# Blocked, double-buffered counting of destinations per pair of chunks, and an early share of the edge-payload moves on the Pool queue

A Trainium2 kernel in raw Bass, reviewed for correctness before it was run.

## The reference

~~~python
import numpy as np
import jax
import jax.numpy as jnp
def _softmax(x, axis=-1):
    return jax.nn.softmax(x, axis=axis)
def _gelu(x):
    return jax.nn.gelu(x, approximate=True)
def _silu(x):
    return jax.nn.silu(x)
def _sigmoid(x):
    return jax.nn.sigmoid(x)
def _layernorm(x, axis=-1, eps=1e-05):
    m = jnp.mean(x, axis=axis, keepdims=True)
    v = jnp.var(x, axis=axis, keepdims=True)
    return (x - m) / jnp.sqrt(v + eps)
def _scatter_add(tgt, idx, src, axis=0):
    return tgt.at[idx].add(src)
def _segment_sum(src, seg, n):
    return jax.ops.segment_sum(src, seg, n)
kernel_name = 'mk_gnn_preln_d4_gnn_r32_33dd9b'
def setup_inputs(seed: int=0):
    np.random.seed(seed)
    _w = jnp.asarray
    def _rec_inputs():
        import jax
        import jax.numpy as jnp
        _gk = jax.random.key(seed)
        x = -0.000202 + 1 * jax.random.normal(jax.random.fold_in(_gk, 1), (3125, 64), jnp.float32)
        _s = jax.random.randint(jax.random.fold_in(_gk, 2), (50000,), 0, 3125, jnp.int32)
        _d = jax.random.randint(jax.random.fold_in(_gk, 3), (50000,), 0, 3125, jnp.int32)
        _loop = jnp.arange(3125, dtype=jnp.int32)
        src = jnp.concatenate([_s, _d, _loop])
        dst = jnp.concatenate([_d, _s, _loop])
        _o = jnp.argsort(dst, stable=True)
        src = src[_o]
        dst = dst[_o]
        edge_attr_16 = 0.000196303 + 1.00016 * jax.random.normal(jax.random.fold_in(_gk, 11), (103125, 16), jnp.float32)
        edge_attr_32 = 0.000189758 + 1.00013 * jax.random.normal(jax.random.fold_in(_gk, 12), (103125, 32), jnp.float32)
        return (x, src, dst, edge_attr_16, edge_attr_32)
    x, src, dst, edge_attr_16, edge_attr_32 = _rec_inputs()
    def _L0_gnn_setup():
        import jax, jax.numpy as jnp
        import numpy as np
        N_NODES = 3125
        N_EDGES = 50000
        IN_CH = 64
        OUT_CH = 64
        EDGE_DIM = 16
        key = jax.random.key(seed)
        ks = jax.random.split(key, 8)
        x = jax.random.normal(ks[0], (N_NODES, IN_CH), dtype=jnp.float32)
        edge_index = jax.random.randint(ks[1], (2, N_EDGES), 0, N_NODES, dtype=jnp.int64)
        edge_attr = jax.random.normal(ks[2], (N_EDGES, EDGE_DIM), dtype=jnp.float32)
        W_l = jax.random.normal(ks[3], (IN_CH, OUT_CH), dtype=jnp.float32) / np.sqrt(IN_CH)
        b_l = jnp.zeros((OUT_CH,), dtype=jnp.float32)
        W_r = jax.random.normal(ks[4], (IN_CH, OUT_CH), dtype=jnp.float32) / np.sqrt(IN_CH)
        W_e = jax.random.normal(ks[5], (EDGE_DIM, OUT_CH), dtype=jnp.float32) / np.sqrt(EDGE_DIM)
        b_e = jax.random.normal(ks[6], (OUT_CH,), dtype=jnp.float32) * 0.01
        return {'x': x, 'edge_index': edge_index, 'edge_attr': edge_attr, 'W_l': W_l, 'b_l': b_l, 'W_r': W_r, 'W_e': W_e, 'b_e': b_e}
    _L0_gnn_all = _L0_gnn_setup()
    _L0_gnn_in = {k: v for k, v in _L0_gnn_all.items() if k in ('W_l', 'b_l', 'W_r', 'W_e', 'b_e')}
    del _L0_gnn_all
    def _L1_gnn_setup():
        import jax, jax.numpy as jnp
        import numpy as np
        N_NODES = 3125
        N_EDGES = 50000
        IN_CH = 64
        OUT_CH = 64
        key = jax.random.key(seed)
        k_x, k_e, k_w, k_b = jax.random.split(key, 4)
        x = jax.random.normal(k_x, (N_NODES, IN_CH), dtype=jnp.float32)
        edge_index = jax.random.randint(k_e, (2, N_EDGES), 0, N_NODES, dtype=jnp.int64)
        limit = float(np.sqrt(6.0 / (IN_CH + OUT_CH)))
        W = jax.random.uniform(k_w, (IN_CH, OUT_CH), dtype=jnp.float32, minval=-limit, maxval=limit)
        b = jnp.zeros((OUT_CH,), dtype=jnp.float32)
        return {'x': x, 'edge_index': edge_index, 'W': W, 'b': b}
    _L1_gnn_all = _L1_gnn_setup()
    _L1_gnn_in = {k: v for k, v in _L1_gnn_all.items() if k in ('W', 'b')}
    del _L1_gnn_all
    def _L2_gnn_setup():
        import jax, jax.numpy as jnp
        import numpy as np
        N_NODES = 50000
        N_EDGES = 25000
        N_FEAT = 64
        N_LAYERS = 3
        key = jax.random.key(seed)
        k1, k2, k3 = jax.random.split(key, 3)
        x = jax.random.normal(k1, (N_NODES, N_FEAT), dtype=jnp.float32)
        edge_index = jax.random.randint(k2, (2, N_EDGES), 0, N_NODES, dtype=jnp.int64)
        bound = 1.0 / np.sqrt(N_FEAT)
        weights = jax.random.uniform(k3, (N_LAYERS, N_FEAT, N_FEAT), dtype=jnp.float32, minval=-bound, maxval=bound)
        return {'x': x, 'edge_index': edge_index, 'weights': weights}
    _L2_gnn_all = _L2_gnn_setup()
    _L2_gnn_in = {k: v for k, v in _L2_gnn_all.items() if k in ('weights',)}
    del _L2_gnn_all
    def _L3_gnn_setup():
        import jax, jax.numpy as jnp
        import numpy as np
        N_NODES = 3125
        N_EDGES = 50000
        NODE_F = 64
        EDGE_F = 32
        BN_EPS = 1e-05
        key = jax.random.key(seed)
        ks = jax.random.split(key, 8)
        in_dim = 2 * NODE_F + EDGE_F
        scale = 1.0 / np.sqrt(in_dim)
        return {'node_attrs': jax.random.normal(ks[0], (N_NODES, NODE_F), jnp.float32), 'edge_index': jax.random.randint(ks[1], (2, N_EDGES), 0, N_NODES, jnp.int64), 'edge_attrs': jax.random.normal(ks[2], (N_EDGES, EDGE_F), jnp.float32), 'W_f': jax.random.normal(ks[3], (in_dim, NODE_F), jnp.float32) * scale, 'b_f': jnp.zeros((NODE_F,), jnp.float32), 'W_s': jax.random.normal(ks[4], (in_dim, NODE_F), jnp.float32) * scale, 'b_s': jnp.zeros((NODE_F,), jnp.float32), 'gamma': jnp.ones((NODE_F,), jnp.float32), 'beta': jnp.zeros((NODE_F,), jnp.float32)}
    _L3_gnn_all = _L3_gnn_setup()
    _L3_gnn_in = {k: v for k, v in _L3_gnn_all.items() if k in ('W_f', 'b_f', 'W_s', 'b_s', 'gamma', 'beta')}
    del _L3_gnn_all
    return {'x': x, 'src': src, 'dst': dst, 'edge_attr_16': edge_attr_16, 'edge_attr_32': edge_attr_32, 'L0_gnn_W_l': _L0_gnn_in['W_l'], 'L0_gnn_b_l': _L0_gnn_in['b_l'], 'L0_gnn_W_r': _L0_gnn_in['W_r'], 'L0_gnn_W_e': _L0_gnn_in['W_e'], 'L0_gnn_b_e': _L0_gnn_in['b_e'], 'L1_gnn_W': _L1_gnn_in['W'], 'L1_gnn_b': _L1_gnn_in['b'], 'L2_gnn_weights': _L2_gnn_in['weights'], 'L3_gnn_W_f': _L3_gnn_in['W_f'], 'L3_gnn_b_f': _L3_gnn_in['b_f'], 'L3_gnn_W_s': _L3_gnn_in['W_s'], 'L3_gnn_b_s': _L3_gnn_in['b_s'], 'L3_gnn_gamma': _L3_gnn_in['gamma'], 'L3_gnn_beta': _L3_gnn_in['beta']}
def reference(x, src, dst, edge_attr_16, edge_attr_32, L0_gnn_W_l, L0_gnn_b_l, L0_gnn_W_r, L0_gnn_W_e, L0_gnn_b_e, L1_gnn_W, L1_gnn_b, L2_gnn_weights, L3_gnn_W_f, L3_gnn_b_f, L3_gnn_W_s, L3_gnn_b_s, L3_gnn_gamma, L3_gnn_beta):
    import jax
    import jax.numpy as jnp
    def _L0_gnn_ref(x, edge_index, edge_attr, W_l, b_l, W_r, W_e, b_e):
        import jax, jax.numpy as jnp
        import numpy as np
        N_NODES = 3125
        N_EDGES = 50000
        IN_CH = 64
        OUT_CH = 64
        EDGE_DIM = 16
        N = x.shape[0]
        row, col = (edge_index[0], edge_index[1])
        x_j = x[row]
        agg = jax.ops.segment_sum(x_j, col, num_segments=N)
        cnt = jax.ops.segment_sum(jnp.ones((row.shape[0],), x.dtype), col, num_segments=N)
        mean = agg / jnp.maximum(cnt, 1.0)[:, None]
        out = mean @ W_l + b_l + x @ W_r
        e = edge_attr @ W_e + b_e
        out = out + jnp.zeros_like(out).at[col].set(e)
        return out
    def _L1_gnn_ref(x, edge_index, W, b):
        import jax, jax.numpy as jnp
        import numpy as np
        N_NODES = 3125
        N_EDGES = 50000
        IN_CH = 64
        OUT_CH = 64
        N = x.shape[0]
        loop = jnp.arange(N, dtype=edge_index.dtype)
        src = jnp.concatenate([edge_index[0], loop])
        dst = jnp.concatenate([edge_index[1], loop])
        ew = jnp.ones(src.shape[0], dtype=x.dtype)
        deg = jax.ops.segment_sum(ew, dst, num_segments=N)
        dinv = jnp.where(deg > 0, jax.lax.rsqrt(deg), jnp.zeros_like(deg))
        norm = dinv[src] * dinv[dst]
        h = x @ W
        msg = h[src] * norm[:, None]
        out = jax.ops.segment_sum(msg, dst, num_segments=N)
        return out + b
    def _L2_gnn_ref(x, edge_index, weights):
        import jax, jax.numpy as jnp
        import numpy as np
        N_NODES = 50000
        N_EDGES = 25000
        N_FEAT = 64
        N_LAYERS = 3
        n = x.shape[0]
        self_idx = jnp.arange(n, dtype=edge_index.dtype)
        src = jnp.concatenate([edge_index[0], self_idx])
        dst = jnp.concatenate([edge_index[1], self_idx])
        deg = jax.ops.segment_sum(jnp.ones(src.shape[0], dtype=x.dtype), dst, num_segments=n)
        inv_deg = (1.0 / jnp.maximum(deg, 1.0))[:, None]
        for l in range(weights.shape[0]):
            agg = jax.ops.segment_sum(x[src], dst, num_segments=n) * inv_deg
            x = agg @ weights[l].T
        return x
    def _L3_gnn_ref(node_attrs, edge_index, edge_attrs, W_f, b_f, W_s, b_s, gamma, beta):
        import jax, jax.numpy as jnp
        import numpy as np
        N_NODES = 3125
        N_EDGES = 50000
        NODE_F = 64
        EDGE_F = 32
        BN_EPS = 1e-05
        source, target = (edge_index[0], edge_index[1])
        x_i = node_attrs[source]
        x_j = node_attrs[target]
        z = jnp.concatenate([x_i, x_j, edge_attrs], axis=-1)
        h = jax.nn.sigmoid(z @ W_f + b_f) * jax.nn.softplus(z @ W_s + b_s)
        message = jax.ops.segment_sum(h, source, num_segments=node_attrs.shape[0])
        mean = jnp.mean(message, axis=0)
        var = jnp.mean((message - mean) ** 2, axis=0)
        normed = (message - mean) * jax.lax.rsqrt(var + BN_EPS) * gamma + beta
        return node_attrs + normed
    edge_index = jnp.stack([src, dst])
    h = jnp.maximum(_layernorm(x, axis=-1), 0.0)
    x = x + _L0_gnn_ref(h, edge_index, edge_attr_16, L0_gnn_W_l, L0_gnn_b_l, L0_gnn_W_r, L0_gnn_W_e, L0_gnn_b_e)
    h = jnp.maximum(_layernorm(x, axis=-1), 0.0)
    x = x + _L1_gnn_ref(h, edge_index, L1_gnn_W, L1_gnn_b)
    h = jnp.maximum(_layernorm(x, axis=-1), 0.0)
    x = x + _L2_gnn_ref(h, edge_index, L2_gnn_weights)
    h = jnp.maximum(_layernorm(x, axis=-1), 0.0)
    x = x + _L3_gnn_ref(h, edge_index, edge_attr_32, L3_gnn_W_f, L3_gnn_b_f, L3_gnn_W_s, L3_gnn_b_s, L3_gnn_gamma, L3_gnn_beta)
    return x
_drawn_inputs = setup_inputs
def setup_inputs(seed=0):
    import zlib
    import numpy as np
    out = dict(_drawn_inputs(seed))
    spreads = {'L0_gnn_b_l': (0.0, 0.1),
     'L1_gnn_b': (0.0, 0.1),
     'L3_gnn_b_f': (0.0, 0.8),
     'L3_gnn_b_s': (0.0, 0.8),
     'L3_gnn_gamma': (1.0, 0.2),
     'L3_gnn_beta': (0.0, 0.275)}
    factors = {'L0_gnn_b_e': 8.0}
    for name, (base, spread) in spreads.items():
        noise = np.random.default_rng([zlib.crc32(name.encode()), seed]).standard_normal(out[name].shape)
        drawn = base * np.exp(spread * noise) if base else spread * noise
        out[name] = jnp.asarray(drawn.astype(out[name].dtype))
    for name, factor in factors.items():
        out[name] = (out[name] * factor).astype(out[name].dtype)
    return out
~~~

## The kernel before

This version passed the check below.

Parts that the change does not touch are left out, as marked.

~~~python
import concourse.bass as bass
from concourse import mybir
from concourse.bass import ds
from contextlib import ExitStack
N_NODES = 3125
FEAT = 64
N_EDGES = 103125
P = 128
TILES = -(-N_NODES // P)
NPAD = TILES * P
LAST = N_NODES - (TILES - 1) * P
CHUNKS = -(-N_EDGES // (8 * P)) * 8
PAIRS = CHUNKS // 2
QUADS = CHUNKS // 4
QPR = 2
QUAD_ROWS = QUADS // QPR
EDGE_F = 32
EDGE_D = 16
LAYERS = 5
GROUPS = -(-TILES // 4)
ECAT = EDGE_D + 2
PAD = 4095
WIN = 64
WINDOWS = NPAD // WIN
MOV = TILES * WIN
SPAN = 512
SPANS = (N_EDGES + TILES * (SPAN - 1)) // SPAN
TABLE = SPANS * SPAN
PAYLOAD = EDGE_F + 2
MOVED = -(-N_EDGES // P)
BATCH = 13
FILL = 8
ARENA = 18600
def gnn_program(nc, x, src_cols, dst_cols, dst_rows, e16, e32, sage_wl, sage_bl, sage_wr, sage_we,
                sage_be, gcn_w, gcn_b, mean_wt, wf, bf_, ws, bs_, gamma, beta, out):
    f32, bf16, i32, i16 = mybir.dt.float32, mybir.dt.bfloat16, mybir.dt.int32, mybir.dt.int16
    ALU, ACT, AX = mybir.AluOpType, mybir.ActivationFunctionType, mybir.AxisListType
    table_e = nc.dram_tensor("table_e", [TABLE + P, PAYLOAD], f32, kind="Internal").ap()
    table_q = nc.dram_tensor("table_q", [NPAD, 2 * FEAT], f32, kind="Internal").ap()
    with ExitStack() as ctx:
        def sb(name, shape, dt):
            return ctx.enter_context(nc.sbuf_tensor(name, shape, dt))
        def sem(name):
            return ctx.enter_context(nc.semaphore(name))
        adj = sb("adj", [P, TILES * NPAD], bf16)
        arena = sb("arena", [P, ARENA], bf16)
        A3 = adj[:, :].rearrange("p (k d) -> p k d", k=TILES)
        def views(base, wanted, limit):
            found, at = {}, 0
            for name, words, dt in wanted:
                v = base[:, at:at + 2 * words]
                found[name] = v if dt == bf16 else v.bitcast(dt)
                at += 2 * words
            assert at <= limit, at
            return found
        B = views(arena, [("iota", MOV // 2, i16), ("key_lo", CHUNKS, f32), ("key_mv", CHUNKS, f32),
                          ("oh_lo", 2 * P, bf16), ("oh_mv", 2 * MOV, bf16), ("edge_at", CHUNKS, i32),
                          ("ends", CHUNKS, i16), ("payload", 2 * BATCH * PAYLOAD, f32), ("moving", 2 * BATCH, i32),
                          ("wgrid", 3 * WINDOWS, f32), ("iota_f", P, f32),
                          ("lo_base", P, f32), ("lo_far", 2 * P, bf16)], ARENA)
        E = views(B["oh_mv"], [("tmp_i", P, i32), ("bounds", 8, f32), ("row", 5 * WINDOWS, f32),
                               ("fill", FILL * PAYLOAD, f32), ("before", P, f32)], 4 * MOV)
        tmp_i, bounds = E["tmp_i"], E["bounds"]
        row = E["row"][0:1, :].rearrange("p (k w) -> p k w", k=5)
        wgrid = B["wgrid"].rearrange("p (k w) -> p k w", k=3)
        payload = B["payload"].rearrange("p (b c w) -> p b c w", b=2, c=BATCH)
        ends = B["ends"].rearrange("p (c w) -> p c w", w=2)
        oh_lo = B["oh_lo"].rearrange("p (s n) -> p s n", s=4)
        oh_mv = B["oh_mv"].rearrange("p (s n) -> p s n", s=4)
        lo_far = B["lo_far"].rearrange("p (s n) -> p s n", s=4)
        S = views(adj, [("src_i", CHUNKS, i32), ("dst_i", CHUNKS, i32), ("ka", CHUNKS, i32), ("kb", CHUNKS, i32),
                        ("quad_dst", QPR * 512, i32), ("dlo", CHUNKS, f32), ("dhi", CHUNKS, i32),
                        ("oh_dhi", CHUNKS * TILES // 2, bf16), ("oh_dlo", 8 * P // 2, bf16),
                        ("seen", PAIRS * TILES // 2, bf16), ("seen_at", PAIRS * TILES, f32),
                        ("rows", TILES * 256, i32), ("pair_no", PAIRS, i32), ("edge_no", 256, i32),
                        ("node_no", TILES, i32), ("tile_no", TILES, i32), ("win_i", 3 * WINDOWS, i32),
                        ("hit", QPR * 2 * WINDOWS, f32)], TILES * NPAD)
        hit = S["hit"].rearrange("p (q a w) -> p q a w", q=QPR, a=2)
        R = views(S["seen"], [("tile_f", CHUNKS, f32), ("rank", CHUNKS, f32), ("mine", CHUNKS, f32),
                              ("at", CHUNKS, f32), ("counts", TILES, f32), ("spans", TILES, f32),
                              ("spans_i", TILES, i32), ("base", TILES, f32), ("upto", TILES, f32),
                              ("dump_i", 1, i32), ("dump", 1, f32)], PAIRS * TILES)
        oh_tile = S["seen_at"].bitcast(bf16).rearrange("p (t c) -> p t c", t=TILES)
        L = views(arena, [("x", TILES * FEAT, f32), ("h", TILES * FEAT, f32), ("t", TILES * FEAT, f32),
                          ("y12", TILES * FEAT, bf16), ("y3", TILES * 33, bf16),
                          ("t12", 1024, f32), ("t3", 1024, f32)], ARENA)
        xs, hs, ts = (L[k].rearrange("p (t f) -> p t f", f=FEAT) for k in ("x", "h", "t"))
        y12 = L["y12"].rearrange("p (t f) -> p t f", f=2 * FEAT)
# ... lines 89 to 91 left out
        M = views(adj, [("p3", TILES * 3 * FEAT, bf16), ("pf", TILES * 2 * FEAT, f32), ("lane", P, f32),
                        ("lane_i", P, i32), ("pay", 4 * 4 * PAYLOAD, f32), ("now", 16, i32), ("gq", 2 * 512, f32),
                        ("oh", 4 * 256, bf16), ("oht", 2 * 256, bf16), ("et", 4 * P, f32), ("w_edge", 2 * P, f32), ("z", 2 * 512, f32),
                        ("ab", 2 * 512, f32), ("ln", 2 * 512, f32), ("gate", 2 * 256, f32), ("val", 2 * 256, f32),
                        ("hm", 256, f32), ("m1", 256, bf16), ("m2", 256, bf16), ("m3", 256, bf16),
                        ("msg", TILES * FEAT, f32), ("pq", 2 * 128, f32), ("zeros", 256, bf16),
                        ("span_no", SPANS, i32), ("is_upto", SPANS * TILES, f32), ("tile_f", SPANS, f32),
                        ("tile_of", SPANS, i32)], TILES * NPAD)
        w_edge = M["w_edge"][0:2 * PAYLOAD, :]
        ident = sb("ident", [P, P], f32)
# ... lines 102 to 124 left out
        ps = ctx.enter_context(nc.psum_tensor("ps", [P, 8 * 512], f32))
# ... lines 126 to 173 left out
        def _(sp):
            nonlocal n_weights
            sp.dma_start(S["dst_i"], dst_cols).then_inc(s_in, 16)
            sp.dma_start(S["src_i"], src_cols).then_inc(s_in, 16)
            sp.dma_start(S["quad_dst"][0:QUAD_ROWS, :],
# ... lines 179 to 181 left out
            sp.dma_start(table_e[0:TABLE, :].rearrange("(p n r) w -> p n (r w)", p=P, r=FILL),
                         E["fill"].unsqueeze(1).broadcast_to([P, reps, FILL * PAYLOAD])).then_inc(s_fill, 16)
            sp.wait_ge(s_wz, 1)
            w_list = [sage_wl, gcn_w] + [mean_wt[64 * l:64 * (l + 1), :] for l in range(3)]
# ... lines 186 to 196 left out
            for to, of in moves:
                sp.dma_start(to, of).then_inc(s_w, 16)
            n_weights = len(moves)
            e32_chunks = e32.rearrange("(c p) w -> p c w", p=P)
            for b in range(2):
                sp.dma_start(payload[:, b, :, 0:EDGE_F], e32_chunks[:, BATCH * b:BATCH * (b + 1), :]).then_inc(s_e32[b], 16)
            with sp.Fori(1, MOVED // (2 * BATCH)) as i:
                for b in range(2):
                    sp.wait_ge(s_moved[b], i * (16 * BATCH))
                    sp.dma_start(payload[:, b, :, 0:EDGE_F],
                                 e32_chunks[:, ds(i * (2 * BATCH) + BATCH * b, BATCH), :]).then_inc(s_e32[b], 16)
            sp.wait_ge(s_adj, WINDOWS + 2)
            for b in range(2):
                sp.wait_ge(s_moved[b], 16 * BATCH * (MOVED // (2 * BATCH)))
            sp.dma_start(xs, x.rearrange("(t p) f -> p t f", p=P)).then_inc(s_x, 16)
            sp.wait_ge(s_wb0, 1)
            for c in range(2):
                for k, w in enumerate((wf, ws)):
                    sp.dma_start(w_edge[PAYLOAD * c:PAYLOAD * c + EDGE_F, P * c + FEAT * k:P * c + FEAT * (k + 1)],
                                 w[2 * FEAT:2 * FEAT + EDGE_F, :]).then_inc(s_wb, 16)
            for t in range(TILES):
                sp.wait_ge(s_catU, GROUPS + t + 1)
# ... lines 219 to 221 left out
            def load(i, k):
                sp.wait_ge(s_tr, i * 4 + (k + 1))
                sp.wait_ge(s_now, i * 4 + (k + 1))
                sp.dma_start(pay(k), groups[ds(i * (4 * P) + P * k, P), :]).then_inc(s_pay[k], 16)
            with sp.Fori(0, SPANS // 4) as i:
                for k in range(4):
                    load(i, k)
# ... lines 229 to 233 left out
            sp.dma_start(out[full:N_NODES, :], xs[0:LAST, TILES - 1, :]).then_inc(s_out, 16)
            sp.wait_ge(s_out, 32)
        @block.gpsimd
        def _(pool):
            g = nc.gpsimd
            g.iota(tmp_i[:], pattern=[[1, P]], base=0, channel_multiplier=-1)
            g.iota(B["iota"], pattern=[[1, MOV]], base=0, channel_multiplier=0)
            g.iota(S["win_i"][:, 0:WINDOWS], pattern=[[WIN, WINDOWS]], base=0, channel_multiplier=0)
            g.iota(S["win_i"][:, WINDOWS:2 * WINDOWS], pattern=[[WIN, WINDOWS]], base=WIN, channel_multiplier=0)
            g.iota(S["win_i"][:, 2 * WINDOWS:3 * WINDOWS], pattern=[[P, WINDOWS]], base=0, channel_multiplier=0)
            g.iota(pnum_i[:, 0:QPR], pattern=[[1, QPR]], base=1, channel_multiplier=QPR)
            g.iota(pnum_i[:, QPR:2 * QPR], pattern=[[-1, QPR]], base=QUADS, channel_multiplier=-QPR)
            g.iota(S["tile_no"], pattern=[[1, TILES]], base=0, channel_multiplier=0)
            g.iota(S["node_no"], pattern=[[P, TILES]], base=0, channel_multiplier=1)
            g.iota(R["dump_i"], pattern=[[1, 1]], base=TABLE, channel_multiplier=1)
            g.iota(S["edge_no"], pattern=[[1, 256]], base=1, channel_multiplier=0)
            g.iota(S["pair_no"], pattern=[[1, PAIRS]], base=1, channel_multiplier=0).then_inc(s_const, 1)
            pool.wait_ge(s_lp, 1)
            pair_rows = dst_rows.rearrange("(r a) e -> r (a e)", a=2)
            for t in range(TILES):
                g.indirect_dma_start(out=S["rows"][:, 256 * t:256 * (t + 1)], out_offset=None, in_=pair_rows,
                                     in_offset=bass.IndirectOffsetOnAxis(ap=gat_i[:, t:t + 1], axis=0)
                                     ).then_inc(s_rows, 16)
            pool.wait_ge(s_gat, 1)
            for t in range(TILES):
                g.indirect_dma_start(out=ecat[:, t, 0:EDGE_D], out_offset=None, in_=e16,
                                     in_offset=bass.IndirectOffsetOnAxis(ap=gat_e[:, t:t + 1], axis=0)
                                     ).then_inc(s_e16, 16)
            pool.wait_ge(s_place, 1)
            pool.wait_ge(s_fill, 16)
            with pool.Fori(0, MOVED // (2 * BATCH)) as i:
                for b in range(2):
                    batch = ds(i * (2 * BATCH) + BATCH * b, BATCH)
                    pool.wait_ge(s_e32[b], i * 16 + 16)
                    pool.sem_inc(s_go, 1)
                    g.tensor_copy(payload[:, b, :, EDGE_F:PAYLOAD], ends[:, batch, :])
                    g.tensor_copy(B["moving"][:, BATCH * b:BATCH * (b + 1)], B["edge_at"][:, batch]).then_inc(s_ids, 1)
                    pool.wait_ge(s_ids, i * 2 + (b + 1))
                    pool.sem_inc(s_go, 1)
                    for c in range(BATCH):
                        at = B["moving"][:, BATCH * b + c:BATCH * b + c + 1]
                        g.indirect_dma_start(out=table_e, out_offset=bass.IndirectOffsetOnAxis(ap=at, axis=0),
                                             in_=payload[:, b, c, :], in_offset=None).then_inc(s_moved[b], 16)
            pool.wait_ge(s_used, LAYERS * GROUPS + 2)
            g.iota(M["lane_i"], pattern=[[1, P]], base=0, channel_multiplier=0)
            g.iota(M["span_no"], pattern=[[1, SPANS]], base=0, channel_multiplier=0).then_inc(s_io3, 1)
            for b in range(2):
                pool.wait_ge(s_pq[b], 16 * ((TILES + 1 - b) // 2))
            pool.sem_inc(s_now, 4)
            def indices(i, k):
                pool.wait_ge(s_pay[k % 4], (i + k // 4) * 16 + 16)
                pool.sem_inc(s_go, 1)
                g.tensor_copy(M["now"][:, 4 * (k % 4):4 * (k % 4) + 4], pay_of(k % 4)[:, :, PAYLOAD - 1]).then_inc(s_now, 1)
            def gather(i, k):
                pool.wait_ge(s_now, i * 4 + (k + 5))
                pool.wait_ge(s_add, i * 4 + (k + 1))
                pool.sem_inc(s_go, 1)
                for c in range(4):
                    at = M["now"][:, 4 * (k % 4) + c:4 * (k % 4) + c + 1]
                    g.indirect_dma_start(out=pair_of("gq", k % 2, 512)[:, P * c:P * (c + 1)], out_offset=None,
                                         in_=table_q, in_offset=bass.IndirectOffsetOnAxis(ap=at, axis=0)
                                         ).then_inc(s_g[k % 2], 16)
            indices(0, 0)
            with pool.Fori(0, SPANS // 4) as i:
                for k in range(4):
                    indices(i, k + 1)
# ... lines 300 to 304 left out
        def _(v):
            dve = nc.vector
            chain = [0]
            def link(ins):
                chain[0] += 1
                ins.then_inc(s_ch, 1)
                v.wait_ge(s_ch, chain[0])
            dve.memset(w12[:], 0.0)
            dve.memset(bpq[:], 0.0)
# ... lines 314 to 316 left out
            link(dve.memset(E["fill"], 0.0))
            dve.memset(fill[:, :, EDGE_F:EDGE_F + 1], float(PAD)).then_inc(s_fs, 1)
            dve.memset(ones[:], 1.0)
            dve.memset(zeros[:], 0.0)
# ... lines 321 to 330 left out
            for q in range(QPR):
                dve.tensor_scalar(hit[r, q, 0, :], wgrid[r, 0, :], bounds[r, QPR + q:QPR + q + 1], None, ALU.is_le).then_inc(s_ch, 1)
            chain[0] += QPR
            v.wait_ge(s_ch, chain[0])
            for q in range(QPR):
                dve.scalar_tensor_tensor(hit[r, q, 0, :], wgrid[r, 1, :], bounds[r, q:q + 1], hit[r, q, 0, :],
                                         ALU.is_gt, ALU.mult).then_inc(s_ch, 1)
            chain[0] += QPR
            v.wait_ge(s_ch, chain[0])
            for q in range(QPR):
                dve.tensor_scalar(hit[r, q, 1, :], hit[r, q, 0, :], pnum[r, 0, q:q + 1], None, ALU.mult).then_inc(s_ch, 1)
            chain[0] += QPR
            v.wait_ge(s_ch, chain[0])
            for q in range(QPR):
                last = dve.tensor_scalar(hit[r, q, 0, :], hit[r, q, 0, :], pnum[r, 1, q:q + 1], None, ALU.mult)
            last.then_inc(s_hit, 1)
            v.wait_ge(s_in, 32)
            src_i, dst_i, ka, kb = S["src_i"], S["dst_i"], S["ka"], S["kb"]
            dve.tensor_scalar(ka, dst_i, 6, 7, ALU.logical_shift_right, ALU.logical_shift_left)
            link(dve.tensor_scalar(kb, src_i, P - 1, None, ALU.bitwise_and))
            link(dve.tensor_tensor(B["key_lo"], ka, kb, ALU.add))
            dve.tensor_scalar(ka, src_i, 7, 6, ALU.logical_shift_right, ALU.logical_shift_left)
            link(dve.tensor_scalar(kb, dst_i, WIN - 1, None, ALU.bitwise_and))
            link(dve.tensor_tensor(B["key_mv"], ka, kb, ALU.add))
            dve.tensor_scalar(S["dhi"], dst_i, 7, None, ALU.logical_shift_right)
            link(dve.tensor_scalar(kb, dst_i, P - 1, None, ALU.bitwise_and))
            link(dve.tensor_copy(S["dlo"], kb))
            oh_dhi = S["oh_dhi"].rearrange("p (c t) -> p c t", t=TILES)
            big = [P, CHUNKS, TILES]
            link(dve.tensor_tensor(oh_dhi, S["tile_no"].unsqueeze(1).broadcast_to(big),
                                   S["dhi"].unsqueeze(2).broadcast_to(big), ALU.is_equal))
            v.wait_ge(s_hitT, 1)
            dve.tensor_reduce(ext[:, 0:1], ps[0:WINDOWS, 0:QUADS], AX.X, ALU.max)
            dve.tensor_reduce(ext[:, 1:2], ps[0:WINDOWS, 512:512 + QUADS], AX.X, ALU.max).then_inc(s_ext, 1)
            v.wait_ge(s_extT, 1)
            er = ps[0:1, 1024:1024 + 2 * WINDOWS]
            link(dve.memset(row[:, 4, :], 0.0))
            link(dve.tensor_scalar(row[:, 0, :], er[:, 0:WINDOWS], -1.0, float(QUADS), ALU.mult, ALU.add))
            link(dve.tensor_scalar(row[:, 0, :], row[:, 0, :], float(QUADS - 2), None, ALU.min))
            link(dve.tensor_tensor(row[:, 1, :], er[:, WINDOWS:2 * WINDOWS], row[:, 0, :], ALU.subtract))
            link(dve.tensor_scalar(row[:, 1, :], row[:, 1, :], 2.0, None, ALU.max))
            link(dve.tensor_tensor_scan(row[:, 2, :], row[:, 1, :], row[:, 4, :], 0.0, ALU.add, ALU.add))
            link(dve.tensor_tensor(row[:, 3, :], row[:, 2, :], row[:, 1, :], ALU.subtract))
            dve.tensor_copy(trip[:, 0:2, :], row[:, 0:2, :])
            link(dve.tensor_copy(trip[:, 2, :], row[:, 3, :]))
            link(dve.tensor_scalar(E["before"], tmp_i[:], 0.0, None, ALU.is_gt))
            link(dve.tensor_scalar(kb, src_i, 7, None, ALU.logical_shift_right))
            dve.tensor_copy(R["dump"], R["dump_i"])
            link(dve.tensor_copy(R["tile_f"], kb))
            for t in range(TILES):
                dve.tensor_scalar(oh_tile[:, t, :], R["tile_f"], float(t), None, ALU.is_equal).then_inc(s_tiles, 1)
            link(dve.tensor_scalar(kb, src_i, P - 1, None, ALU.bitwise_and))
            dve.tensor_copy(ends[:, :, 0], kb)
            dve.tensor_copy(ends[:, :, 1], dst_i)
            v.wait_ge(s_pre, 1)
            total, earlier = bank(3)[:, 0:TILES], bank(3)[:, 64:64 + TILES]
            link(dve.tensor_scalar(R["spans"], total, float(SPAN - 1), None, ALU.add))
            link(dve.tensor_copy(R["spans_i"], R["spans"]))
            link(dve.tensor_scalar(R["spans_i"], R["spans_i"], 9, None, ALU.logical_shift_right))
            link(dve.tensor_copy(R["spans"], R["spans_i"]))
            link(dve.tensor_scalar(R["spans"], R["spans"], 1.0, None, ALU.max))
            link(dve.tensor_tensor_scan(R["upto"], R["spans"], ones[:, 0:TILES], 0.0, ALU.add, ALU.mult))
            link(dve.tensor_tensor(span0[:], R["upto"], R["spans"], ALU.subtract))
            link(dve.tensor_scalar(R["base"], span0[:], float(SPAN), -1.0, ALU.mult, ALU.add))
            link(dve.tensor_tensor(R["base"], R["base"], earlier, ALU.add))
            link(dve.memset(R["at"], 0.0))
            end = slice(MOVED - 1, MOVED)
            link(dve.tensor_scalar(R["at"][:, end], R["tile_f"][:, end], float(PAD >> 7), R["dump"], ALU.is_equal, ALU.mult))
            rank, mine, at = R["rank"], R["mine"], R["at"]
            every = ones[:, 0:1].broadcast_to([P, CHUNKS])
            with v.Fori(0, TILES) as t:
                own = oh_tile[:, ds(t, 1), :].rearrange("p o c -> p (o c)")
                dve.tensor_tensor_scan(rank, own, every, R["base"][:, ds(t, 1)], ALU.add, ALU.mult).then_inc(s_rank, 1)
                v.wait_ge(s_rank, t * 3 + 1)
                dve.tensor_tensor(mine, rank, own, ALU.mult).then_inc(s_rank, 1)
                v.wait_ge(s_rank, t * 3 + 2)
                dve.tensor_tensor(at, at, mine, ALU.add).then_inc(s_rank, 1)
                v.wait_ge(s_rank, t * 3 + 3)
            dve.tensor_copy(B["edge_at"], at).then_inc(s_place, 1)
            v.wait_ge(s_place, 1)
            v.sem_inc(s_seen_c, 8)
            with v.Fori(0, PAIRS // 4) as i:
                for c in range(8):
                    v.wait_ge(s_seen_c, i * 8 + (c + 1))
                    dve.tensor_scalar(S["oh_dlo"][:, P * c:P * (c + 1)], B["iota"][:, 0:P],
                                      S["dlo"][:, ds(i * 8 + c, 1)], None, ALU.is_equal).then_inc(s_seen_o, 1)
            v.wait_ge(s_seen_a, PAIRS // 2 + 2)
            big = [P, PAIRS, TILES]
            link(dve.scalar_tensor_tensor(
                S["seen_at"].rearrange("p (r t) -> p r t", t=TILES), S["seen"].rearrange("p (r t) -> p r t", t=TILES),
                0.0, S["pair_no"].unsqueeze(2).broadcast_to(big), ALU.is_gt, ALU.mult))
            link(dve.tensor_reduce(last_pair[:], S["seen_at"].rearrange("p (r t) -> p t r", t=TILES), AX.X, ALU.max))
            dve.tensor_scalar(gat_i[:], last_pair[:], -1.0, 0.0, ALU.add, ALU.max).then_inc(s_lp, 1)
            v.wait_ge(s_rows, 16 * TILES)
            rows = S["rows"].rearrange("p (t e) -> p t e", t=TILES)
            big = [P, TILES, 256]
            link(dve.tensor_tensor(rows, rows, S["node_no"].unsqueeze(2).broadcast_to(big), ALU.is_equal))
            link(dve.tensor_tensor(rows, rows, S["edge_no"].unsqueeze(1).broadcast_to(big), ALU.mult))
            link(dve.tensor_reduce(stat[:, 0, :], rows, AX.X, ALU.max))
            link(dve.tensor_scalar(stat[:, 1, :], last_pair[:], 256.0, -257.0, ALU.mult, ALU.add))
            link(dve.tensor_tensor(stat[:, 1, :], stat[:, 1, :], stat[:, 0, :], ALU.add))
            link(dve.tensor_scalar(stat[:, 1, :], stat[:, 1, :], 0.0, None, ALU.max))
            dve.tensor_copy(gat_e[:], stat[:, 1, :]).then_inc(s_gat, 1)
            link(dve.tensor_copy(B["iota_f"], B["iota"][:, 0:P]))
            v.wait_ge(s_gat, 1)
            v.wait_ge(s_fill, 16)
            v.sem_inc(s_ready, 1)
            def window_chunks(w, first, before, j):
                for a in range(4):
                    v.wait_ge(s_chunk, (before + j) * 4 + (a + 1))
                    dve.tensor_scalar(oh_mv[:, a, :], B["iota"], B["key_mv"][:, chunk_of(first, j, a)], None,
                                      ALU.is_equal).then_inc(s_oh, 1)
            with v.Fori(0, WINDOWS) as w:
                first, count, before = window_trip(v, w)
                with v.Fori(0, count) as j:
                    window_chunks(w, first, before, j)
            v.wait_ge(s_adj, WINDOWS + 2)
            v.wait_ge(s_w, 16 * n_weights)
            link(dve.tensor_scalar(stat[:, 1, :], last_pair[:], 0.0, None, ALU.is_gt))
# ... lines 450 to 476 left out
            for l in range(LAYERS):
# ... lines 478 to 488 left out
                for g in range(GROUPS):
                    b, n = g % 2, min(4, TILES - 4 * g)
                    G = GROUPS * l + g
# ... lines 492 to 563 left out
            def source_rows(i, k):
# ... lines 565 to 567 left out
                dve.tensor_tensor(M["oh"][:, 512 * (k % 4):512 * (k % 4) + 512].rearrange("p (c n) -> p c n", c=4),
                                  M["lane"].unsqueeze(1).broadcast_to(big),
                                  pay_of(k % 4)[:, :, EDGE_F:EDGE_F + 1].broadcast_to(big),
                                  ALU.is_equal).then_inc(s_oh3, 1)
            def add_rows(i, k):
                b = k % 2
# ... lines 574 to 620 left out
            link(dve.tensor_scalar(bn[:, 0, :], bank(6, FEAT), -1.0 / N_NODES, None, ALU.mult))
            link(dve.tensor_tensor(msg, msg, bn[:, 0:1, :].broadcast_to(wide), ALU.add))
            dve.tensor_tensor(ts, msg, msg, ALU.mult).then_inc(s_sq, 1)
            v.wait_ge(s_sqs, 1)
# ... lines 625 to 627 left out
            link(dve.tensor_tensor(bn[:, 2, :], bn[:, 2, :], vecs[:, 1, :], ALU.mult))
            link(dve.tensor_tensor(msg, msg, bn[:, 2:3, :].broadcast_to(wide), ALU.mult))
            link(dve.tensor_tensor(msg, msg, vecs[:, 2:3, :].broadcast_to(wide), ALU.add))
            dve.tensor_tensor(xs, xs, msg, ALU.add).then_inc(s_fin, 1)
        @block.scalar
        def _(act):
            a = nc.scalar
            a.preload_act_table(ACT.Sqrt)
            for t in range(TILES):
                act.wait_ge(s_tiles, t + 1)
                last = a.activation(oh_tile[:, t, :], oh_tile[:, t, :], ACT.Identity,
                                    accum_out=R["counts"][:, t:t + 1])
            last.then_inc(s_counts, 1)
            act.sem_inc(s_seen_a, 2)
            with act.Fori(0, PAIRS // 4) as i:
                for b in range(2):
                    act.wait_ge(s_seen_c, i * 8 + (4 * b + 12))
                    a.copy(S["seen"][:, ds(i * (4 * TILES) + 2 * TILES * b, 2 * TILES)],
                           bank(4 + b, 2 * TILES)).then_inc(s_seen_a, 1)
            act.wait_ge(s_ready, 1)
            act.sem_inc(s_adj, 2)
            def low_rows(first, before, j):
                for h in range(2):
                    act.wait_ge(s_chunk, (before + j) * 4 + (2 * h + 2))
                    for c in range(2 * h, 2 * h + 2):
                        last = a.activation(lo_far[:, c, :], B["lo_base"], ACT.Abs, scale=-1.0,
                                            bias=B["key_lo"][:, chunk_of(first, j, c)])
                    last.then_inc(s_far, 1)
                    act.wait_ge(s_far, (before + j) * 2 + (h + 1))
                    a.activation(oh_lo[:, 2 * h:2 * h + 2, :], lo_far[:, 2 * h:2 * h + 2, :], ACT.Relu,
                                 scale=-1.0, bias=1.0).then_inc(s_lo, 1)
            def window_copy(b, w):
                act.wait_ge(s_win, w + 1)
                a.copy(A3[:, :, ds(w * WIN, WIN)],
                       adj_acc[b].rearrange("p (k d) -> p k d", d=WIN)).then_inc(s_adj, 1)
            def window_rows(w, b=None):
                first, count, before = window_trip(act, w)
                a.activation(B["lo_base"], B["iota_f"], ACT.Identity, bias=wgrid[:, 2, ds(w, 1)]).then_inc(s_base, 1)
                act.wait_ge(s_base, w + 1)
                low_rows(first, before, 0)
                if b is not None:
# ... lines 669 to 678 left out
            def root():
                n_var[0] += 1
                act.wait_ge(s_var, n_var[0])
                a.activation(stat[:, 2, :], stat[:, 1, :], ACT.Sqrt).then_inc(s_std, 1)
            def cat_group(at, with_last):
                g = at % GROUPS
                b, n = g % 2, min(4, TILES - 4 * g)
                act.wait_ge(s_catT, at + 1)
                if with_last:
                    a.copy(t3[0:ECAT, b, 0:P * n], bank(7)[0:ECAT, 0:P * n])
                a.copy(t12[0:FEAT, b, 0:P * n], bank(6)[0:FEAT, 0:P * n]).then_inc(s_catS, 1)
            for l in range(LAYERS):
                if l < 3:
                    root()
                for g in range(GROUPS):
                    b, n = g % 2, min(4, TILES - 4 * g)
                    G = GROUPS * l + g
                    act.wait_ge(s_agg, G + 1)
                    if G >= 2:
                        act.wait_ge(s_proj, G - 1)
                    a.copy(t12[:, b, 0:P * n], bank(b, P * n)).then_inc(s_t12, 1)
                if l == 0:
                    root()
# ... lines 702 to 707 left out
            def turned(i, k):
                b = k % 2
                act.wait_ge(s_tr, i * 4 + (k + 5))
                if k >= 2:
                    act.wait_ge(s_z, i * 4 + (k - 1))
                a.copy(pair_of("oht", b, 512), bank(5))
                a.copy(pair_of("et", b, 2 * P)[0:2 * PAYLOAD, :], bank(6, 2 * P)[0:2 * PAYLOAD, :]).then_inc(s_ct, 1)
            def logs(i, k):
                b = k % 2
                z, ab = pair_of("z", b, 512), pair_of("ab", b, 512)
                act.wait_ge(s_add, i * 4 + (k + 3))
                a.activation(ab, z, ACT.Abs).then_inc(s_ab, 1)
                act.wait_ge(s_ab, i * 4 + (k + 1))
                a.activation(ab, ab, ACT.Exp, scale=-1.0).then_inc(s_ex, 1)
                act.wait_ge(s_ex, i * 4 + (k + 1))
                a.activation(pair_of("ln", b, 512), ab, ACT.Ln, bias=1.0).then_inc(s_ln, 1)
            def gate(i, k):
                g = pair_of("gate", k % 2, 256)
                act.wait_ge(s_ga, i * 4 + (k + 1))
                a.activation(g, g, ACT.Exp).then_inc(s_gt, 1)
            turned(0, 0)
# ... lines 729 to 737 left out
            gate(SPANS // 4, 1)
            act.wait_ge(s_bnv, 1)
            a.activation(bn[:, 2, :], bn[:, 1, :], ACT.Sqrt).then_inc(s_bns, 1)
        @block.tensor
        def _(pe):
            mm = nc.tensor.matmul
            pe.wait_ge(s_hit, 1)
            r = slice(0, QUAD_ROWS)
            for a in range(2):
                for q in range(QPR):
                    last = mm(ps[0:WINDOWS, 512 * a + q * QUAD_ROWS:512 * a + (q + 1) * QUAD_ROWS],
                              hit[r, q, a, :], ident[r, 0:QUAD_ROWS], start=True, stop=True)
            last.then_inc(s_hitT, 1)
            pe.wait_ge(s_ext, 1)
            for a in range(2):
                last = mm(ps[0:1, 1024 + WINDOWS * a:1024 + WINDOWS * (a + 1)], ext[:, a:a + 1],
                          ident[0:WINDOWS, 0:WINDOWS], start=True, stop=True)
            last.then_inc(s_extT, 1)
            pe.wait_ge(s_counts, 1)
            mm(bank(3)[:, 0:TILES], ones[:, :], R["counts"], start=True, stop=True)
            mm(bank(3)[:, 64:64 + TILES], E["before"], R["counts"], start=True, stop=True).then_inc(s_pre, 1)
            oh_dhi = S["oh_dhi"].rearrange("p (c t) -> p c t", t=TILES)
            with pe.Fori(0, PAIRS // 4) as i:
                for b in range(2):
                    pe.wait_ge(s_seen_a, i * 2 + (b + 1))
                    for c in range(4 * b, 4 * b + 4):
                        pe.wait_ge(s_seen_o, i * 8 + (c + 1))
                        o = bank(4 + b)[:, TILES * (c % 4 // 2):TILES * (c % 4 // 2 + 1)]
                        mm(o, S["oh_dlo"][:, P * c:P * (c + 1)], oh_dhi[:, ds(i * 8 + c, 1), :],
                           start=(c % 2 == 0), stop=(c % 2 == 1)).then_inc(s_seen_c, 1)
            pe.wait_ge(s_ready, 1)
            pe.sem_inc(s_chunk, 4)
            def window_chunks(b, first, before, j, start):
                for a in range(4):
                    if a % 2 == 0:
                        pe.wait_ge(s_lo, (before + j) * 2 + (a // 2 + 1))
                    pe.wait_ge(s_oh, (before + j) * 4 + (a + 1))
                    for lo in range(0, MOV, 512):
                        n = min(512, MOV - lo)
                        last = mm(adj_acc[b][:, lo:lo + n], oh_lo[:, a, :], oh_mv[:, a, lo:lo + n],
                                  start=start and a == 0, stop=False)
                    last.then_inc(s_chunk, 1)
            with pe.Fori(0, WINDOWS // 2) as i:
                for b in range(2):
                    w = i * 2 + b
                    first, count, before = window_trip(pe, w)
                    pe.wait_ge(s_adj, w + 1)
                    window_chunks(b, first, before, 0, True)
                    with pe.Fori(1, count) as j:
                        window_chunks(b, first, before, j, False)
                    for lo in range(0, MOV, 512):
                        last = mm(adj_acc[b][:, lo:lo + 1], zeros[:, :], zeros[:, 0:1], start=False, stop=True)
                    last.then_inc(s_win, 1)
            def aggregate(l, g):
                b, n = g % 2, min(4, TILES - 4 * g) * P
                G = GROUPS * l + g
# ... lines 794 to 802 left out
            def project(l, g):
                b = g % 2
                G = GROUPS * l + g
# ... lines 806 to 812 left out
                last.then_inc(s_proj, 1)
            def cat_group(at, with_last):
                g = at % GROUPS
                n = min(4, TILES - 4 * g)
# ... lines 817 to 820 left out
                last.then_inc(s_catT, 1)
                pe.wait_ge(s_catS, at + 1)
            pe.wait_ge(s_w, 16 * n_weights)
            pe.sem_inc(s_used, 2)
# ... lines 825 to 846 left out
            for g in range(GROUPS):
                b, n = g % 2, min(4, TILES - 4 * g)
                cat_group(GROUPS + g, False)
                for i in range(n):
# ... lines 851 to 854 left out
                    mm(o, t12[0:FEAT, b, P * i:P * (i + 1)], wpq[:, :], start=True, stop=False)
                    mm(o, ones[0:1, :], bpq[:, :], start=False, stop=True).then_inc(s_catO, 1)
            pe.wait_ge(s_p3, 1)
            pe.wait_ge(s_wb, 16 * 4)
# ... lines 859 to 928 left out
def kernel(x, src, dst, edge_attr_16, edge_attr_32, L0_gnn_W_l, L0_gnn_b_l, L0_gnn_W_r, L0_gnn_W_e, L0_gnn_b_e,
# ... lines 930 to 955 left out
    args = [nc.dram_tensor(k, a.shape, mybir.dt.from_np(a.dtype), kind="ExternalInput").ap()
            for k, a in arrays.items()]
    args.append(nc.dram_tensor("out_x", (N_NODES, FEAT), mybir.dt.float32, kind="ExternalOutput").ap())
# ... lines 959 to 962 left out
~~~

## The change

The pass that records which nodes each pair of edge chunks reaches used one Vector instruction and one semaphore round trip per chunk, after building a one-hot of every destination tile up front. It now works on blocks of eight chunks: two broadcast compares build a 64-wide low one-hot and a 50-wide half-tile one-hot into one of two buffers, TensorE counts each half into its own 64 PSUM partitions, and ScalarE copies a whole block out at once. The Pool queue also starts the first four trips of the edge-table scatter as soon as the edge positions are known, instead of idling until the counting ends.

~~~diff
--- before.py
+++ after.py
@@ -22,14 +22,16 @@
 PAD = 4095
 WIN = 64
 WINDOWS = NPAD // WIN
 MOV = TILES * WIN
+BLOCK = 8
 SPAN = 512
 SPANS = (N_EDGES + TILES * (SPAN - 1)) // SPAN
 TABLE = SPANS * SPAN
 PAYLOAD = EDGE_F + 2
 MOVED = -(-N_EDGES // P)
 BATCH = 13
+EARLY = 4
 FILL = 8
 ARENA = 18600
 def gnn_program(nc, x, src_cols, dst_cols, dst_rows, e16, e32, sage_wl, sage_bl, sage_wr, sage_we,
                 sage_be, gcn_w, gcn_b, mean_wt, wf, bf_, ws, bs_, gamma, beta, out):
@@ -69,12 +71,12 @@
         oh_mv = B["oh_mv"].rearrange("p (s n) -> p s n", s=4)
         lo_far = B["lo_far"].rearrange("p (s n) -> p s n", s=4)
         S = views(adj, [("src_i", CHUNKS, i32), ("dst_i", CHUNKS, i32), ("ka", CHUNKS, i32), ("kb", CHUNKS, i32),
                         ("quad_dst", QPR * 512, i32), ("dlo", CHUNKS, f32), ("dhi", CHUNKS, i32),
-                        ("oh_dhi", CHUNKS * TILES // 2, bf16), ("oh_dlo", 8 * P // 2, bf16),
+                        ("oh_dhi", BLOCK * WINDOWS, bf16), ("oh_dlo", BLOCK * WIN, bf16), ("half_no", WINDOWS, i32),
                         ("seen", PAIRS * TILES // 2, bf16), ("seen_at", PAIRS * TILES, f32),
                         ("rows", TILES * 256, i32), ("pair_no", PAIRS, i32), ("edge_no", 256, i32),
-                        ("node_no", TILES, i32), ("tile_no", TILES, i32), ("win_i", 3 * WINDOWS, i32),
+                        ("node_no", TILES, i32), ("win_i", 3 * WINDOWS, i32),
                         ("hit", QPR * 2 * WINDOWS, f32)], TILES * NPAD)
         hit = S["hit"].rearrange("p (q a w) -> p q a w", q=QPR, a=2)
         R = views(S["seen"], [("tile_f", CHUNKS, f32), ("rank", CHUNKS, f32), ("mine", CHUNKS, f32),
                               ("at", CHUNKS, f32), ("counts", TILES, f32), ("spans", TILES, f32),
@@ -242,13 +244,31 @@
             g.iota(S["win_i"][:, WINDOWS:2 * WINDOWS], pattern=[[WIN, WINDOWS]], base=WIN, channel_multiplier=0)
             g.iota(S["win_i"][:, 2 * WINDOWS:3 * WINDOWS], pattern=[[P, WINDOWS]], base=0, channel_multiplier=0)
             g.iota(pnum_i[:, 0:QPR], pattern=[[1, QPR]], base=1, channel_multiplier=QPR)
             g.iota(pnum_i[:, QPR:2 * QPR], pattern=[[-1, QPR]], base=QUADS, channel_multiplier=-QPR)
-            g.iota(S["tile_no"], pattern=[[1, TILES]], base=0, channel_multiplier=0)
+            g.iota(S["half_no"].rearrange("p (h t) -> p h t", h=2), pattern=[[1, 2], [2, TILES]], base=0,
+                   channel_multiplier=0)
             g.iota(S["node_no"], pattern=[[P, TILES]], base=0, channel_multiplier=1)
             g.iota(R["dump_i"], pattern=[[1, 1]], base=TABLE, channel_multiplier=1)
             g.iota(S["edge_no"], pattern=[[1, 256]], base=1, channel_multiplier=0)
             g.iota(S["pair_no"], pattern=[[1, PAIRS]], base=1, channel_multiplier=0).then_inc(s_const, 1)
+            pool.wait_ge(s_place, 1)
+            pool.wait_ge(s_fill, 16)
+            def move(lo, hi):
+                with pool.Fori(lo, hi) as i:
+                    for b in range(2):
+                        batch = ds(i * (2 * BATCH) + BATCH * b, BATCH)
+                        pool.wait_ge(s_e32[b], i * 16 + 16)
+                        pool.sem_inc(s_go, 1)
+                        g.tensor_copy(payload[:, b, :, EDGE_F:PAYLOAD], ends[:, batch, :])
+                        g.tensor_copy(B["moving"][:, BATCH * b:BATCH * (b + 1)], B["edge_at"][:, batch]).then_inc(s_ids, 1)
+                        pool.wait_ge(s_ids, i * 2 + (b + 1))
+                        pool.sem_inc(s_go, 1)
+                        for c in range(BATCH):
+                            at = B["moving"][:, BATCH * b + c:BATCH * b + c + 1]
+                            g.indirect_dma_start(out=table_e, out_offset=bass.IndirectOffsetOnAxis(ap=at, axis=0),
+                                                 in_=payload[:, b, c, :], in_offset=None).then_inc(s_moved[b], 16)
+            move(0, EARLY)
             pool.wait_ge(s_lp, 1)
             pair_rows = dst_rows.rearrange("(r a) e -> r (a e)", a=2)
             for t in range(TILES):
                 g.indirect_dma_start(out=S["rows"][:, 256 * t:256 * (t + 1)], out_offset=None, in_=pair_rows,
@@ -258,23 +278,9 @@
             for t in range(TILES):
                 g.indirect_dma_start(out=ecat[:, t, 0:EDGE_D], out_offset=None, in_=e16,
                                      in_offset=bass.IndirectOffsetOnAxis(ap=gat_e[:, t:t + 1], axis=0)
                                      ).then_inc(s_e16, 16)
-            pool.wait_ge(s_place, 1)
-            pool.wait_ge(s_fill, 16)
-            with pool.Fori(0, MOVED // (2 * BATCH)) as i:
-                for b in range(2):
-                    batch = ds(i * (2 * BATCH) + BATCH * b, BATCH)
-                    pool.wait_ge(s_e32[b], i * 16 + 16)
-                    pool.sem_inc(s_go, 1)
-                    g.tensor_copy(payload[:, b, :, EDGE_F:PAYLOAD], ends[:, batch, :])
-                    g.tensor_copy(B["moving"][:, BATCH * b:BATCH * (b + 1)], B["edge_at"][:, batch]).then_inc(s_ids, 1)
-                    pool.wait_ge(s_ids, i * 2 + (b + 1))
-                    pool.sem_inc(s_go, 1)
-                    for c in range(BATCH):
-                        at = B["moving"][:, BATCH * b + c:BATCH * b + c + 1]
-                        g.indirect_dma_start(out=table_e, out_offset=bass.IndirectOffsetOnAxis(ap=at, axis=0),
-                                             in_=payload[:, b, c, :], in_offset=None).then_inc(s_moved[b], 16)
+            move(EARLY, MOVED // (2 * BATCH))
             pool.wait_ge(s_used, LAYERS * GROUPS + 2)
             g.iota(M["lane_i"], pattern=[[1, P]], base=0, channel_multiplier=0)
             g.iota(M["span_no"], pattern=[[1, SPANS]], base=0, channel_multiplier=0).then_inc(s_io3, 1)
             for b in range(2):
@@ -351,15 +357,12 @@
             link(dve.tensor_tensor(B["key_lo"], ka, kb, ALU.add))
             dve.tensor_scalar(ka, src_i, 7, 6, ALU.logical_shift_right, ALU.logical_shift_left)
             link(dve.tensor_scalar(kb, dst_i, WIN - 1, None, ALU.bitwise_and))
             link(dve.tensor_tensor(B["key_mv"], ka, kb, ALU.add))
-            dve.tensor_scalar(S["dhi"], dst_i, 7, None, ALU.logical_shift_right)
-            link(dve.tensor_scalar(kb, dst_i, P - 1, None, ALU.bitwise_and))
-            link(dve.tensor_copy(S["dlo"], kb))
-            oh_dhi = S["oh_dhi"].rearrange("p (c t) -> p c t", t=TILES)
-            big = [P, CHUNKS, TILES]
-            link(dve.tensor_tensor(oh_dhi, S["tile_no"].unsqueeze(1).broadcast_to(big),
-                                   S["dhi"].unsqueeze(2).broadcast_to(big), ALU.is_equal))
+            dve.tensor_scalar(S["dhi"], dst_i, 6, None, ALU.logical_shift_right)
+            dve.tensor_copy(S["dlo"], kb).then_inc(s_ch, 1)
+            chain[0] += 1
+            v.wait_ge(s_ch, chain[0])
             v.wait_ge(s_hitT, 1)
             dve.tensor_reduce(ext[:, 0:1], ps[0:WINDOWS, 0:QUADS], AX.X, ALU.max)
             dve.tensor_reduce(ext[:, 1:2], ps[0:WINDOWS, 512:512 + QUADS], AX.X, ALU.max).then_inc(s_ext, 1)
             v.wait_ge(s_extT, 1)
@@ -407,15 +410,23 @@
                 dve.tensor_tensor(at, at, mine, ALU.add).then_inc(s_rank, 1)
                 v.wait_ge(s_rank, t * 3 + 3)
             dve.tensor_copy(B["edge_at"], at).then_inc(s_place, 1)
             v.wait_ge(s_place, 1)
-            v.sem_inc(s_seen_c, 8)
-            with v.Fori(0, PAIRS // 4) as i:
-                for c in range(8):
-                    v.wait_ge(s_seen_c, i * 8 + (c + 1))
-                    dve.tensor_scalar(S["oh_dlo"][:, P * c:P * (c + 1)], B["iota"][:, 0:P],
-                                      S["dlo"][:, ds(i * 8 + c, 1)], None, ALU.is_equal).then_inc(s_seen_o, 1)
-            v.wait_ge(s_seen_a, PAIRS // 2 + 2)
+            dlo2, dhi2 = (S[k].rearrange("p (b c n) -> p b c n", b=2, c=BLOCK) for k in ("oh_dlo", "oh_dhi"))
+            def destination_rows(u, b):
+                v.wait_ge(s_seen_c, u + 1)
+                chunks = ds(u * BLOCK, BLOCK)
+                for to, number, key, n in ((dlo2, B["iota"], S["dlo"], WIN), (dhi2, S["half_no"], S["dhi"], WINDOWS)):
+                    big = [P, BLOCK, n]
+                    last = dve.tensor_tensor(to[:, b, :, :], number[:, 0:n].unsqueeze(1).broadcast_to(big),
+                                             key[:, chunks].unsqueeze(2).broadcast_to(big), ALU.is_equal)
+                last.then_inc(s_seen_o, 1)
+            v.sem_inc(s_seen_c, 2)
+            with v.Fori(0, CHUNKS // (2 * BLOCK)) as i:
+                for b in range(2):
+                    destination_rows(i * 2 + b, b)
+            destination_rows(CHUNKS // BLOCK - 1, 0)
+            v.wait_ge(s_seen_a, CHUNKS // BLOCK + 2)
             big = [P, PAIRS, TILES]
             link(dve.scalar_tensor_tensor(
                 S["seen_at"].rearrange("p (r t) -> p r t", t=TILES), S["seen"].rearrange("p (r t) -> p r t", t=TILES),
                 0.0, S["pair_no"].unsqueeze(2).broadcast_to(big), ALU.is_gt, ALU.mult))
@@ -638,13 +649,16 @@
                 last = a.activation(oh_tile[:, t, :], oh_tile[:, t, :], ACT.Identity,
                                     accum_out=R["counts"][:, t:t + 1])
             last.then_inc(s_counts, 1)
             act.sem_inc(s_seen_a, 2)
-            with act.Fori(0, PAIRS // 4) as i:
+            def keep_counts(u, b):
+                act.wait_ge(s_seen_c, u + 3)
+                n = BLOCK // 2 * TILES
+                a.copy(S["seen"][:, ds(u * n, n)], bank(4 + b, n)).then_inc(s_seen_a, 1)
+            with act.Fori(0, CHUNKS // (2 * BLOCK)) as i:
                 for b in range(2):
-                    act.wait_ge(s_seen_c, i * 8 + (4 * b + 12))
-                    a.copy(S["seen"][:, ds(i * (4 * TILES) + 2 * TILES * b, 2 * TILES)],
-                           bank(4 + b, 2 * TILES)).then_inc(s_seen_a, 1)
+                    keep_counts(i * 2 + b, b)
+            keep_counts(CHUNKS // BLOCK - 1, 0)
             act.wait_ge(s_ready, 1)
             act.sem_inc(s_adj, 2)
             def low_rows(first, before, j):
                 for h in range(2):
@@ -755,17 +769,23 @@
             last.then_inc(s_extT, 1)
             pe.wait_ge(s_counts, 1)
             mm(bank(3)[:, 0:TILES], ones[:, :], R["counts"], start=True, stop=True)
             mm(bank(3)[:, 64:64 + TILES], E["before"], R["counts"], start=True, stop=True).then_inc(s_pre, 1)
-            oh_dhi = S["oh_dhi"].rearrange("p (c t) -> p c t", t=TILES)
-            with pe.Fori(0, PAIRS // 4) as i:
+            dlo2, dhi2 = (S[k].rearrange("p (b c n) -> p b c n", b=2, c=BLOCK) for k in ("oh_dlo", "oh_dhi"))
+            def count_block(u, b):
+                pe.wait_ge(s_seen_a, u + 1)
+                pe.wait_ge(s_seen_o, u + 1)
+                for r in range(BLOCK // 2):
+                    for h in range(2):
+                        o = bank(4 + b)[WIN * h:WIN * (h + 1), TILES * r:TILES * (r + 1)]
+                        for c in range(2):
+                            last = mm(o, dlo2[:, b, 2 * r + c, :], dhi2[:, b, 2 * r + c, TILES * h:TILES * (h + 1)],
+                                      start=(c == 0), stop=(c == 1))
+                last.then_inc(s_seen_c, 1)
+            with pe.Fori(0, CHUNKS // (2 * BLOCK)) as i:
                 for b in range(2):
-                    pe.wait_ge(s_seen_a, i * 2 + (b + 1))
-                    for c in range(4 * b, 4 * b + 4):
-                        pe.wait_ge(s_seen_o, i * 8 + (c + 1))
-                        o = bank(4 + b)[:, TILES * (c % 4 // 2):TILES * (c % 4 // 2 + 1)]
-                        mm(o, S["oh_dlo"][:, P * c:P * (c + 1)], oh_dhi[:, ds(i * 8 + c, 1), :],
-                           start=(c % 2 == 0), stop=(c % 2 == 1)).then_inc(s_seen_c, 1)
+                    count_block(i * 2 + b, b)
+            count_block(CHUNKS // BLOCK - 1, 0)
             pe.wait_ge(s_ready, 1)
             pe.sem_inc(s_chunk, 4)
             def window_chunks(b, first, before, j, start):
                 for a in range(4):
~~~

## The check

The check is the build for the chip, then a run in the instruction-level simulator with its race detector on. The run must end, and the outputs must be finite and agree with the reference within bounds. The ways it can end:

A. it passes
B. a data race: two accesses to the same memory (SBUF, PSUM or DRAM) that nothing orders, a PSUM bank conflict among them
C. a semaphore race: a wait that different increments can meet, or an increment or clear that is not ordered with a wait and can change what the wait sees
D. deadlock or hang: instructions wait on each other for ever, whether the build finds the cycle, the simulator stops, or the run times out
E. NaN or inf turns up in an output or on the way
F. wrong values: finite, but they differ from the reference by more than the check allows
G. a read of memory that was never written or still holds another tile's data, or an access out of bounds
H. the build refuses the kernel: no space, an operand or instruction that the hardware rules do not allow, or a check of the builder such as low-precision accumulation
I. the chip stops the program with an error

## The review, before the run

Sizes: `CHUNKS` is 808, `PAIRS` 404, `TILES` 25, `WINDOWS` 50 and `MOVED` 806. `CHUNKS // BLOCK` is 101. Fifty trips of two blocks plus the tail call with `u = 100`, `b = 0` cover every chunk, and the tail keeps the buffer parity.

**Counting semaphores.** Vector primes `s_seen_c` with 2 and PE adds 1 per block.
- `destination_rows(u)` waits for `u + 1`, so block u−2 has been consumed before its one-hot buffers are rewritten.
- `count_block(u)` waits for `s_seen_o >= u + 1`. It also waits for `s_seen_a >= u + 1`, where ScalarE primed 2, so block u−2 has been copied out of the same bank.
- `keep_counts(u)` waits for `u + 3`, which is the prime plus u+1 blocks.
- The final values are 103 on `s_seen_c` and 103 on `s_seen_a`, equal to `CHUNKS // BLOCK + 2`. No cycle exists.
- PE cannot add before the prime, because it waits on `s_seen_o`, which Vector raises after the prime.
- The increment sits on the last instruction of each block. That relies on in-order completion within an engine, as the unchanged code already does.

**One-hot buffers.** `oh_dhi` has 400 words, or 800 bf16, which is 2·8·50. `oh_dlo` has 512 words, or 1024 bf16, which is 2·8·64. The slice at `TILES * h` starts on a 2-byte boundary, which is legal for bf16.

**Values.**
- `half_no` at `h*25 + t` holds `2t + h`, and `dhi` is `dst >> 6`.
- `dlo` copies `kb`, which at that point still holds `dst & 63` from the `key_mv` computation. `kb` is rewritten only after the copy has been waited for.
- A match lands on partition `64h + (dst & 63)`, which is `dst % 128`, in column `25r + t` of pair `4u + r`. That is the old layout of `seen`.
- Padding 4095 gives 63, above the largest half number 49, so it matches nothing.

**PSUM.** Eight groups share a bank. The Trainium skill's PSUM page says a starting matmul clears written bits over the bank and the quadrants it writes, but keeps the data. Each group's two matmuls are adjacent and the group closes before the next starts, so nothing accumulates over cleared bits. All 128 partitions by 100 columns are written before the copy reads them. Banks 4 and 5 alternate between PE and ScalarE, and Vector's bank 3 is separate. An output starting at partition 64 with 64 columns is a legal column tile under the skill's TensorE page.

**Overlay of `R` on `seen`.** The first `keep_counts` needs the prime, which follows `v.wait_ge(s_place, 1)`. By then Vector has finished with `rank`, `at` and `base`, and PE has read `counts`. `S` shrank, so the limit assertion holds. `tile_no` has no remaining use in the visible code.

**Pool reorder.**
- `move(0, EARLY)` needs `s_place`, `s_fill` and `s_e32`. Vector reaches `s_place` without any Pool gather. In the visible SP code, the payload loads wait only on `s_moved`, `s_wz` and earlier setup.
- `ends` is written by Vector before the `s_place` instruction, so dropping the `s_lp` and `s_gat` waits ahead of the moves loses no needed order.
- The counts continue across the two calls: the second starts at `i = 4`, waits for `s_e32 >= 80`, and uses `s_ids` from 9.
- `payload` and `moving` are reused only after SP saw `s_moved[b]` at `208·i`.
- `rows` now waits behind 104 scatters, which complete independently of it.

**Operand rules.** The low compare mixes int16 `iota` with fp32 `dlo` in `tensor_tensor`. Unchanged code already mixes fp32 `rank` with bf16 `own`, and int16 `iota` with an fp32 scalar. All values are small exact integers. The register offset on the second input follows the existing `mine` product. The two-level `iota` pattern matches its `[2, 25]` view.

The least trusted place is the matmul into `bank(4 + b)[WIN * h:WIN * (h + 1), ...]`, because no visible older matmul writes from partition 64. The mixed-dtype compare comes next.

A 88%, B 3%, C 2%, D 1%, E 0.5%, F 2%, G 1%, H 2%, I 0.5%.

Forecast: A.

## The result

The version passed the check.

## Which parts matter

Each of these was run through the same check:

- the change without its part at lines 642 to 767 (from `with act.Fori(0, PAIRS // 4) as i:`) of the kernel before: was refused by the build ("IndexError: For AP AP { tensor: Py(0x7f315a40ad40), offset: Int(11744), ap: BoxedI64Pairs([[80000, 128], [25, 32], [1, 25]]), const_val: None, runtime_checks: RuntimeChecks(None), dep_tracking_offset: None }, index DynSlice(start=RuntimeValue(val=BinaryOp(left=RuntimeValue(val=RegisterHandles(handles=(RegisterHandle(name="PE_PE___fori_2838_i_snap_2841", engine=PE),)), min_val=0, max_val=100, guaranteed_mod_val=0, out_of_modulus=1), right=RuntimeValue(val=8, min_val=8, max_val=8, guaranteed_mod_val=0, out_of_modulus=8), op=mult), min_val=0, max_val=800, g")

## Why

The full change passed. One partial version was run, and the rest of this account comes from reading the code.

**Producers and consumers had to change together.** The run that kept the old ScalarE and TensorE loops was refused by the build with an `IndexError`. Its access pattern shows `[25, 32]`: the shrunk `oh_dhi` holds 2·8·50 = 800 bf16, so the old view with `t=TILES` has only 32 chunks. The old index `i * 8 + c`, with `i` up to 100, points far past that. Nothing ran, so this run says nothing about ordering or values.

**One-hot buffers.** `v.sem_inc(s_seen_c, 2)` primes the count and each block adds one in `count_block`. `v.wait_ge(s_seen_c, u + 1)` therefore means that blocks 0 to u−2 are consumed before buffer `b` is rewritten. A prime of 3 would let Vector write block u over block u−2 while TensorE still reads it (not run).

**PSUM banks.** ScalarE primes `s_seen_a` with 2. `pe.wait_ge(s_seen_a, u + 1)` means block u−2 has left bank `4 + b` before TensorE writes it again. `act.wait_ge(s_seen_c, u + 3)` means u+1 blocks are counted before the copy. All 101 blocks are covered: 50 trips of two, then `u = 100` with `b = 0`. Vector's last wait, `CHUNKS // BLOCK + 2`, is 103, the prime plus 101 copies.

**Accumulation flags.** Eight groups share a bank, four for each half. By the rule that the review cites, a starting matmul clears written-bits over the bank in the quadrants it writes and leaves data alone. The loop over `c` is innermost, so each group closes before the next one starts. With `c` outermost, the starts for `r` = 1 to 3 would clear the bits of earlier groups. On a chip, their second matmul would then overwrite, losing the counts of chunk `2r` (not run).

**Layout.** `half_no` at `h*25 + t` holds `2t + h`, and `dhi` is `dst >> 6`. A match lands on partition `64h + (dst & 63)`, which is `dst % 128`, in column `25r + t`, as before. `dlo` copies `kb` while it still holds `dst & 63` from the `key_mv` step. The next write to `kb` comes after a wait for that copy. Keeping the old shift of 7 would have selected wrong columns (not run).

**Overlay.** `R` lies on `seen`. ScalarE's first copy needs a count of 3, so it follows the prime, which Vector issues after `v.wait_ge(s_place, 1)`. TensorE read `counts` earlier in its own order. The third count comes from TensorE's block 0, which waits on `s_seen_o` for one-hots that Vector builds after the same wait, so an earlier prime alone would not have removed the order against `at` (not run).

**Pool moves.** `s_place` comes before the counting on Vector and needs none of the Pool gathers, so waiting for it ahead of `s_lp` closes no cycle. The second call starts at `i = 4`. It waits for `s_e32[b]` at 80, which is five loads, and SP's fifth load waits for 4·208 = 832 on `s_moved[b]`. Restarting the index at 0 would have let its first four waits on `s_e32[b]` pass at once, while a load could still be in flight (not run).

The evidence does not say which of these orderings has slack, nor whether the early moves save time.

## On a chip

A simulator pass gives no timing: whether four early trips help is open, because the Trainium skill's SBUF page says a Vector instruction with two SBUF inputs contends with Pool instructions that read SBUF, and the new compares have two. The column tile at partition 64 and the written-bit use agree with the rules that the review cites, but no run on a chip is shown.

## The review in hindsight

The forecast of A was right. The deciding step was counting both semaphores with their primes: "The final values are 103 on `s_seen_c` and 103 on `s_seen_a`, equal to `CHUNKS // BLOCK + 2`." Together with the waits at `u + 1` and `u + 3`, that closed reuse of the one-hot buffers, reuse of the banks and the tail block.

Three other steps carried weight. The review noticed that `kb` still held `dst & 63` when `dlo` was copied, so dropping the old mask was harmless. It placed ScalarE's first copy after Vector's wait on `s_place`, which protects the `R` overlay. It also carried the counts across the split, with `s_e32 >= 80` and `s_ids` from 9.

It called the write to partition 64 the least trusted place and closed it by the rule on column tiles; the pass agrees. On the shared bank it gave the real reason, that "Each group's two matmuls are adjacent and the group closes before the next starts". It did not note how much depends on `c` being the innermost loop. That is an omission in explanation, not an error. No step in it is contradicted by the runs.

## What to carry to other kernels

When per-item signalling becomes per-block signalling, recount each semaphore as prime plus blocks, check which block each wait proves finished, and check that an odd tail keeps the buffer parity. When several matmul groups share a PSUM bank and quadrant, check that each group closes before another one starts. When a full-size buffer shrinks to a ring, every consumer's index must shrink too; here the build refused the old index. When a loop is split across other waits, let the second part keep the global trip number in its waits.
